# Ordering weight preparation in borrowed ring slots ahead of the product loop in a raw-semaphore CIN and top-MLP kernel

A Trainium2 kernel in raw Bass, reviewed for correctness before it was run.

## The reference

~~~python
import numpy as np
import jax
import jax.numpy as jnp
def _softmax(x, axis=-1):
    return jax.nn.softmax(x, axis=axis)
def _gelu(x):
    return jax.nn.gelu(x, approximate=True)
def _silu(x):
    return jax.nn.silu(x)
def _sigmoid(x):
    return jax.nn.sigmoid(x)
def _layernorm(x, axis=-1, eps=1e-05):
    m = jnp.mean(x, axis=axis, keepdims=True)
    v = jnp.var(x, axis=axis, keepdims=True)
    return (x - m) / jnp.sqrt(v + eps)
def _scatter_add(tgt, idx, src, axis=0):
    return tgt.at[idx].add(src)
def _segment_sum(src, seg, n):
    return jax.ops.segment_sum(src, seg, n)
kernel_name = 'mk_dlrm_tower_d1_rec_r8_7016a3'
def setup_inputs(seed: int=0):
    np.random.seed(seed)
    _w = jnp.asarray
    def _rec_inputs():
        import jax
        import jax.numpy as jnp
        _tk = jax.random.key(seed)
        dense_ctx = jax.random.normal(jax.random.fold_in(_tk, 190), (1024, 16), jnp.float32)
        ids = jnp.stack([jax.random.randint(jax.random.fold_in(_tk, 200 + f), (1024,), 0, v, jnp.int32) for f, v in enumerate([1250, 1000, 12500, 1250, 125000, 12500, 1250, 1250, 1250, 1250, 1000, 1250, 1000, 125000, 1000, 125000, 1250, 1250, 12500, 125000, 12500, 12500, 1250, 1000, 1250, 1000, 1250, 125000, 12500, 1000, 1000, 1000, 12500, 1250, 1250, 125000, 125000, 1250, 1000])], axis=1)
        tbl_0 = 0.05 * jax.random.normal(jax.random.fold_in(_tk, 500 + 0), (1250, 16), jnp.float32)
        tbl_1 = 0.05 * jax.random.normal(jax.random.fold_in(_tk, 500 + 1), (1000, 16), jnp.float32)
        tbl_2 = 0.05 * jax.random.normal(jax.random.fold_in(_tk, 500 + 2), (12500, 16), jnp.float32)
        tbl_3 = 0.05 * jax.random.normal(jax.random.fold_in(_tk, 500 + 3), (1250, 16), jnp.float32)
        tbl_4 = 0.05 * jax.random.normal(jax.random.fold_in(_tk, 500 + 4), (125000, 16), jnp.float32)
        tbl_5 = 0.05 * jax.random.normal(jax.random.fold_in(_tk, 500 + 5), (12500, 16), jnp.float32)
        tbl_6 = 0.05 * jax.random.normal(jax.random.fold_in(_tk, 500 + 6), (1250, 16), jnp.float32)
        tbl_7 = 0.05 * jax.random.normal(jax.random.fold_in(_tk, 500 + 7), (1250, 16), jnp.float32)
        tbl_8 = 0.05 * jax.random.normal(jax.random.fold_in(_tk, 500 + 8), (1250, 16), jnp.float32)
        tbl_9 = 0.05 * jax.random.normal(jax.random.fold_in(_tk, 500 + 9), (1250, 16), jnp.float32)
        tbl_10 = 0.05 * jax.random.normal(jax.random.fold_in(_tk, 500 + 10), (1000, 16), jnp.float32)
        tbl_11 = 0.05 * jax.random.normal(jax.random.fold_in(_tk, 500 + 11), (1250, 16), jnp.float32)
        tbl_12 = 0.05 * jax.random.normal(jax.random.fold_in(_tk, 500 + 12), (1000, 16), jnp.float32)
        tbl_13 = 0.05 * jax.random.normal(jax.random.fold_in(_tk, 500 + 13), (125000, 16), jnp.float32)
        tbl_14 = 0.05 * jax.random.normal(jax.random.fold_in(_tk, 500 + 14), (1000, 16), jnp.float32)
        tbl_15 = 0.05 * jax.random.normal(jax.random.fold_in(_tk, 500 + 15), (125000, 16), jnp.float32)
        tbl_16 = 0.05 * jax.random.normal(jax.random.fold_in(_tk, 500 + 16), (1250, 16), jnp.float32)
        tbl_17 = 0.05 * jax.random.normal(jax.random.fold_in(_tk, 500 + 17), (1250, 16), jnp.float32)
        tbl_18 = 0.05 * jax.random.normal(jax.random.fold_in(_tk, 500 + 18), (12500, 16), jnp.float32)
        tbl_19 = 0.05 * jax.random.normal(jax.random.fold_in(_tk, 500 + 19), (125000, 16), jnp.float32)
        tbl_20 = 0.05 * jax.random.normal(jax.random.fold_in(_tk, 500 + 20), (12500, 16), jnp.float32)
        tbl_21 = 0.05 * jax.random.normal(jax.random.fold_in(_tk, 500 + 21), (12500, 16), jnp.float32)
        tbl_22 = 0.05 * jax.random.normal(jax.random.fold_in(_tk, 500 + 22), (1250, 16), jnp.float32)
        tbl_23 = 0.05 * jax.random.normal(jax.random.fold_in(_tk, 500 + 23), (1000, 16), jnp.float32)
        tbl_24 = 0.05 * jax.random.normal(jax.random.fold_in(_tk, 500 + 24), (1250, 16), jnp.float32)
        tbl_25 = 0.05 * jax.random.normal(jax.random.fold_in(_tk, 500 + 25), (1000, 16), jnp.float32)
        tbl_26 = 0.05 * jax.random.normal(jax.random.fold_in(_tk, 500 + 26), (1250, 16), jnp.float32)
        tbl_27 = 0.05 * jax.random.normal(jax.random.fold_in(_tk, 500 + 27), (125000, 16), jnp.float32)
        tbl_28 = 0.05 * jax.random.normal(jax.random.fold_in(_tk, 500 + 28), (12500, 16), jnp.float32)
        tbl_29 = 0.05 * jax.random.normal(jax.random.fold_in(_tk, 500 + 29), (1000, 16), jnp.float32)
        tbl_30 = 0.05 * jax.random.normal(jax.random.fold_in(_tk, 500 + 30), (1000, 16), jnp.float32)
        tbl_31 = 0.05 * jax.random.normal(jax.random.fold_in(_tk, 500 + 31), (1000, 16), jnp.float32)
        tbl_32 = 0.05 * jax.random.normal(jax.random.fold_in(_tk, 500 + 32), (12500, 16), jnp.float32)
        tbl_33 = 0.05 * jax.random.normal(jax.random.fold_in(_tk, 500 + 33), (1250, 16), jnp.float32)
        tbl_34 = 0.05 * jax.random.normal(jax.random.fold_in(_tk, 500 + 34), (1250, 16), jnp.float32)
        tbl_35 = 0.05 * jax.random.normal(jax.random.fold_in(_tk, 500 + 35), (125000, 16), jnp.float32)
        tbl_36 = 0.05 * jax.random.normal(jax.random.fold_in(_tk, 500 + 36), (125000, 16), jnp.float32)
        tbl_37 = 0.05 * jax.random.normal(jax.random.fold_in(_tk, 500 + 37), (1250, 16), jnp.float32)
        tbl_38 = 0.05 * jax.random.normal(jax.random.fold_in(_tk, 500 + 38), (1000, 16), jnp.float32)
        _rk = jax.random.fold_in(_tk, 7)
        W_top1 = 0.0606339 * jax.random.normal(jax.random.fold_in(_tk, 801), (272, 512), jnp.float32)
        W_top2 = 0.0441942 * jax.random.normal(jax.random.fold_in(_tk, 802), (512, 256), jnp.float32)
        W_top3 = 0.0625 * jax.random.normal(jax.random.fold_in(_tk, 803), (256, 1), jnp.float32)
        b_top1 = jnp.zeros((512,), jnp.float32)
        b_top2 = jnp.zeros((256,), jnp.float32)
        return (dense_ctx, ids, tbl_0, tbl_1, tbl_2, tbl_3, tbl_4, tbl_5, tbl_6, tbl_7, tbl_8, tbl_9, tbl_10, tbl_11, tbl_12, tbl_13, tbl_14, tbl_15, tbl_16, tbl_17, tbl_18, tbl_19, tbl_20, tbl_21, tbl_22, tbl_23, tbl_24, tbl_25, tbl_26, tbl_27, tbl_28, tbl_29, tbl_30, tbl_31, tbl_32, tbl_33, tbl_34, tbl_35, tbl_36, tbl_37, tbl_38, W_top1, b_top1, W_top2, b_top2, W_top3)
    dense_ctx, ids, tbl_0, tbl_1, tbl_2, tbl_3, tbl_4, tbl_5, tbl_6, tbl_7, tbl_8, tbl_9, tbl_10, tbl_11, tbl_12, tbl_13, tbl_14, tbl_15, tbl_16, tbl_17, tbl_18, tbl_19, tbl_20, tbl_21, tbl_22, tbl_23, tbl_24, tbl_25, tbl_26, tbl_27, tbl_28, tbl_29, tbl_30, tbl_31, tbl_32, tbl_33, tbl_34, tbl_35, tbl_36, tbl_37, tbl_38, W_top1, b_top1, W_top2, b_top2, W_top3 = _rec_inputs()
    def _L0_rec_setup():
        import jax, jax.numpy as jnp
        import numpy as np
        B, F0, D = (256, 39, 16)
        LAYER_SIZES = [128, 128, 128]
        key = jax.random.key(seed)
        ks = jax.random.split(key, 1 + 2 * len(LAYER_SIZES))
        inputs = jax.random.normal(ks[0], (B, F0, D), dtype=jnp.float32)
        out = {'inputs': inputs}
        field_nums = [F0]
        for i, size in enumerate(LAYER_SIZES):
            fk = field_nums[-1]
            fan_in = F0 * fk
            scale = np.sqrt(2.0 / (fan_in + size)).astype(np.float32)
            out[f'w{i}'] = jax.random.normal(ks[1 + 2 * i], (F0, fk, size), dtype=jnp.float32) * scale
            out[f'b{i}'] = jnp.zeros((size,), dtype=jnp.float32)
            field_nums.append(size // 2)
        return out
    _L0_rec_all = _L0_rec_setup()
    _L0_rec_in = {k: v for k, v in _L0_rec_all.items() if k in ('w0', 'w1', 'w2', 'b0', 'b1', 'b2')}
    del _L0_rec_all
    return {'dense_ctx': dense_ctx, 'ids': ids, 'tbl_0': tbl_0, 'tbl_1': tbl_1, 'tbl_2': tbl_2, 'tbl_3': tbl_3, 'tbl_4': tbl_4, 'tbl_5': tbl_5, 'tbl_6': tbl_6, 'tbl_7': tbl_7, 'tbl_8': tbl_8, 'tbl_9': tbl_9, 'tbl_10': tbl_10, 'tbl_11': tbl_11, 'tbl_12': tbl_12, 'tbl_13': tbl_13, 'tbl_14': tbl_14, 'tbl_15': tbl_15, 'tbl_16': tbl_16, 'tbl_17': tbl_17, 'tbl_18': tbl_18, 'tbl_19': tbl_19, 'tbl_20': tbl_20, 'tbl_21': tbl_21, 'tbl_22': tbl_22, 'tbl_23': tbl_23, 'tbl_24': tbl_24, 'tbl_25': tbl_25, 'tbl_26': tbl_26, 'tbl_27': tbl_27, 'tbl_28': tbl_28, 'tbl_29': tbl_29, 'tbl_30': tbl_30, 'tbl_31': tbl_31, 'tbl_32': tbl_32, 'tbl_33': tbl_33, 'tbl_34': tbl_34, 'tbl_35': tbl_35, 'tbl_36': tbl_36, 'tbl_37': tbl_37, 'tbl_38': tbl_38, 'W_top1': W_top1, 'b_top1': b_top1, 'W_top2': W_top2, 'b_top2': b_top2, 'W_top3': W_top3, 'L0_rec_w0': _L0_rec_in['w0'], 'L0_rec_w1': _L0_rec_in['w1'], 'L0_rec_w2': _L0_rec_in['w2'], 'L0_rec_b0': _L0_rec_in['b0'], 'L0_rec_b1': _L0_rec_in['b1'], 'L0_rec_b2': _L0_rec_in['b2']}
def reference(dense_ctx, ids, tbl_0, tbl_1, tbl_2, tbl_3, tbl_4, tbl_5, tbl_6, tbl_7, tbl_8, tbl_9, tbl_10, tbl_11, tbl_12, tbl_13, tbl_14, tbl_15, tbl_16, tbl_17, tbl_18, tbl_19, tbl_20, tbl_21, tbl_22, tbl_23, tbl_24, tbl_25, tbl_26, tbl_27, tbl_28, tbl_29, tbl_30, tbl_31, tbl_32, tbl_33, tbl_34, tbl_35, tbl_36, tbl_37, tbl_38, W_top1, b_top1, W_top2, b_top2, W_top3, L0_rec_w0, L0_rec_w1, L0_rec_w2, L0_rec_b0, L0_rec_b1, L0_rec_b2):
    import jax
    import jax.numpy as jnp
    def _L0_rec_ref(inputs, w0, w1, w2, b0, b1, b2):
        import jax, jax.numpy as jnp
        import numpy as np
        B, F0, D = (256, 39, 16)
        LAYER_SIZES = [128, 128, 128]
        x0 = inputs
        xk = inputs
        params = [(w0, b0), (w1, b1), (w2, b2)]
        n_layers = len(params)
        direct = []
        for idx, (W, b) in enumerate(params):
            z = jnp.einsum('bhd,bkd,hks->bsd', x0, xk, W) + b[None, :, None]
            z = jax.nn.relu(z)
            if idx != n_layers - 1:
                half = z.shape[1] // 2
                xk = z[:, :half, :]
                direct.append(z[:, half:, :])
            else:
                direct.append(z)
        logit = jnp.sum(jnp.concatenate(direct, axis=1), axis=-1)
        return logit
    e = jnp.stack([tbl_0[ids[:, 0]], tbl_1[ids[:, 1]], tbl_2[ids[:, 2]], tbl_3[ids[:, 3]], tbl_4[ids[:, 4]], tbl_5[ids[:, 5]], tbl_6[ids[:, 6]], tbl_7[ids[:, 7]], tbl_8[ids[:, 8]], tbl_9[ids[:, 9]], tbl_10[ids[:, 10]], tbl_11[ids[:, 11]], tbl_12[ids[:, 12]], tbl_13[ids[:, 13]], tbl_14[ids[:, 14]], tbl_15[ids[:, 15]], tbl_16[ids[:, 16]], tbl_17[ids[:, 17]], tbl_18[ids[:, 18]], tbl_19[ids[:, 19]], tbl_20[ids[:, 20]], tbl_21[ids[:, 21]], tbl_22[ids[:, 22]], tbl_23[ids[:, 23]], tbl_24[ids[:, 24]], tbl_25[ids[:, 25]], tbl_26[ids[:, 26]], tbl_27[ids[:, 27]], tbl_28[ids[:, 28]], tbl_29[ids[:, 29]], tbl_30[ids[:, 30]], tbl_31[ids[:, 31]], tbl_32[ids[:, 32]], tbl_33[ids[:, 33]], tbl_34[ids[:, 34]], tbl_35[ids[:, 35]], tbl_36[ids[:, 36]], tbl_37[ids[:, 37]], tbl_38[ids[:, 38]]], axis=1)
    z = _L0_rec_ref(e, L0_rec_w0, L0_rec_w1, L0_rec_w2, L0_rec_b0, L0_rec_b1, L0_rec_b2)
    z = z.reshape(z.shape[0], -1)
    h = jnp.concatenate([z, dense_ctx], axis=1)
    h = jnp.maximum(h @ W_top1 + b_top1, 0.0)
    h = jnp.maximum(h @ W_top2 + b_top2, 0.0)
    y = h @ W_top3
    return y
_drawn_inputs = setup_inputs
def setup_inputs(seed=0):
    import zlib
    import numpy as np
    out = dict(_drawn_inputs(seed))
    spreads = {'b_top1': (0.0, 2.0),
     'b_top2': (0.0, 2.0),
     'L0_rec_b0': (0.0, 0.34),
     'L0_rec_b1': (0.0, 0.535),
     'L0_rec_b2': (0.0, 0.8)}
    factors = {'tbl_0': 8.0,
     'tbl_1': 8.0,
     'tbl_2': 8.0,
     'tbl_3': 8.0,
     'tbl_4': 8.0,
     'tbl_5': 8.0,
     'tbl_6': 8.0,
     'tbl_7': 8.0,
     'tbl_8': 8.0,
     'tbl_9': 8.0,
     'tbl_10': 8.0,
     'tbl_11': 8.0,
     'tbl_12': 8.0,
     'tbl_13': 8.0,
     'tbl_14': 8.0,
     'tbl_15': 8.0,
     'tbl_16': 8.0,
     'tbl_17': 8.0,
     'tbl_18': 8.0,
     'tbl_19': 8.0,
     'tbl_20': 8.0,
     'tbl_21': 8.0,
     'tbl_22': 8.0,
     'tbl_23': 8.0,
     'tbl_24': 8.0,
     'tbl_25': 8.0,
     'tbl_26': 8.0,
     'tbl_27': 8.0,
     'tbl_28': 8.0,
     'tbl_29': 8.0,
     'tbl_30': 8.0,
     'tbl_31': 8.0,
     'tbl_32': 8.0,
     'tbl_33': 8.0,
     'tbl_34': 8.0,
     'tbl_35': 8.0,
     'tbl_36': 8.0,
     'tbl_37': 8.0,
     'tbl_38': 8.0,
     'L0_rec_w0': 8.0,
     'L0_rec_w1': 6.24,
     'L0_rec_w2': 4.552,
     'dense_ctx': 8.0}
    for name, (base, spread) in spreads.items():
        noise = np.random.default_rng([zlib.crc32(name.encode()), seed]).standard_normal(out[name].shape)
        drawn = base * np.exp(spread * noise) if base else spread * noise
        out[name] = jnp.asarray(drawn.astype(out[name].dtype))
    for name, factor in factors.items():
        out[name] = (out[name] * factor).astype(out[name].dtype)
    return out
~~~

## The kernel before

This version failed with a data race:

~~~text
RaceCondition: Single-core race (core 0)
WRITE(prod) without proper synchronization with prior op READ(prod) which is DVE instruction #5, but this WRITE is only synchronized with DVE instructions through #2.
Prior Instruction I-459 : DVE TensorTensor wait:S[whi_ready]>=2 out=[dt.float32r@w1_lo_set:[[1536, 128], [1, 1536]]] in=[dt.float32@prod_set:[[8192, 128], [1, 1536]], dt.float32@w1_hi_set:[[1536, 128], [1, 1536]]] op=AluOpType.subtract  update:S[wlo_ready]++1
Current Instruction I-464 : DVE TensorTensor wait:S[rot_loaded]>=48 out=[dt.float32@prod_set:[[8192, 117], [1, 2048]]] in=[dt.float32@x0_rot_set:[[3584, 117], [1, 2048]], dt.float32@ps_set+1536:[[4096, 117], [0, 4], [1, 512]]] op=AluOpType.mult  update:S[prod_ready]++1
~~~

~~~python
from contextlib import ExitStack
import concourse.bass as bass
from concourse import mybir
F32 = mybir.dt.float32
F32R = mybir.dt.float32r
I32 = mybir.dt.int32
ALU = mybir.AluOpType
ACT = mybir.ActivationFunctionType
AX_X = mybir.AxisListType.X
P = 128
FIELDS = 39
DIM = 16
BATCH = 1024
SIZE = 128
HALF = SIZE // 2
TILE = 512
SAMPLES = TILE // DIM
TILES = BATCH // SAMPLES
GROUPS = P // FIELDS
GP = GROUPS * FIELDS
SLOTS = -(-SAMPLES // GROUPS)
LAST_SLOTS = SAMPLES - (GROUPS - 1) * SLOTS
ROTATIONS = FIELDS // 2 + 1
C0 = -(-ROTATIONS // GROUPS)
C0_ROWS = [FIELDS * min(GROUPS, ROTATIONS - GROUPS * c) for c in range(C0)]
C1 = -(-FIELDS // 2)
C1_ROWS = [HALF * min(2, FIELDS - 2 * c) for c in range(C1)]
UNIT = 4
NATIVE, OWN, POOL = range(3)
UNITS0 = [(OWN, 0, 4), (NATIVE, 4, C0)]
UNITS1 = [(POOL, 0, 4), (NATIVE, 12, 16), (OWN, 4, 8), (POOL, 8, 12), (NATIVE, 16, C1)]
SPLIT0 = 4
SPLIT1 = 12
TAKEN0 = [1, 0]
TAKEN1 = [1, 0, 4, 2, 3]
AHEAD = len(UNITS0) + len(UNITS1)
TURN = len(UNITS0) + 2 * len(UNITS1)
AT0, AT2, AT1 = AHEAD, AHEAD + len(UNITS0), AHEAD + len(UNITS0) + len(UNITS1)
ORDER = UNITS0 + UNITS1 + UNITS0 + UNITS1 + UNITS1
ORDER_END = UNITS0 + UNITS1 + UNITS1
RING = 4
POOL_RING = 2
assert TURN % RING == 0
def count(kind, n, t=0, order=ORDER):
    return sum(u[0] == kind for u in order[:n]) + t * sum(u[0] == kind for u in ORDER[AHEAD:])
def count_split(n, t=0, order=ORDER):
    return count(OWN, n, t, order) + count(POOL, n, t, order)
H1 = 512
H2 = 256
CTX = 16
M1 = H1 // P
M2 = H2 // P
BANK = 512
NH = BATCH // BANK
def tower(nc, table, ids, offsets, ctx_t, w0a, w0b, w1, w2, b0, b1, b2, wt1, bt1, wt2, bt2, wt3, out):
    with ExitStack() as ctx:
        def sb(name, shape, dt=F32):
            return ctx.enter_context(nc.sbuf_tensor(name, shape, dt))
        def sem(name):
            return ctx.enter_context(nc.semaphore(name))
        x0_dram = nc.dram_tensor("x0_rows", [TILES, 2 * FIELDS, TILE], F32, kind="Internal").ap()
        ids_sb = sb("ids_sb", [GP, TILES * SLOTS], I32)
        offsets_sb = sb("offsets_sb", [GP, SLOTS], I32)
        rows_sb = sb("rows_sb", [GP, SLOTS], I32)
        gathered = sb("gathered", [GP, SLOTS * DIM])
        x0_rep = sb("x0_rep", [GP, TILE])
        x0_rot = sb("x0_rot", [GP, C0, TILE])
        x0_spread = sb("x0_spread", [P, C1, TILE])
        prod = sb("prod", [P, RING, UNIT, TILE])
        own_hi = sb("own_hi", [P, UNIT, TILE], F32R)
        own_lo = sb("own_lo", [P, UNIT, TILE], F32R)
        pool_hi = sb("pool_hi", [P, POOL_RING, UNIT, TILE], F32R)
        pool_lo = sb("pool_lo", [P, POOL_RING, UNIT, TILE], F32R)
        direct01 = sb("direct01", [P, TILE])
        direct2 = sb("direct2", [P, TILE])
        w0_sb = sb("w0_sb", [GP, C0, SIZE])
        w1_sb = sb("w1_sb", [P, C1 - SPLIT1, SIZE])
        w2_sb = sb("w2_sb", [P, C1 - SPLIT1, SIZE])
        w0_hi = sb("w0_hi", [GP, SPLIT0, SIZE], F32R)
        w0_lo = sb("w0_lo", [GP, SPLIT0, SIZE], F32R)
        w1_hi = sb("w1_hi", [P, SPLIT1, SIZE], F32R)
        w1_lo = sb("w1_lo", [P, SPLIT1, SIZE], F32R)
        w2_hi = sb("w2_hi", [P, SPLIT1, SIZE], F32R)
        w2_lo = sb("w2_lo", [P, SPLIT1, SIZE], F32R)
        b0_sb = sb("b0_sb", [P, 1])
        b1_sb = sb("b1_sb", [P, 1])
        b2_sb = sb("b2_sb", [P, 1])
        z = sb("z", [P, 2, BATCH])
        ctx_sb = sb("ctx_sb", [CTX, BATCH])
        wt1_sb = sb("wt1_sb", [P, 2, H1])
        wt1c_sb = sb("wt1c_sb", [CTX, H1])
        wt2_sb = sb("wt2_sb", [P, M1, H2])
        wt3_sb = sb("wt3_sb", [P, M2])
        bt1_sb = sb("bt1_sb", [P, M1])
        bt2_sb = sb("bt2_sb", [P, M2])
        def staged(slot, rows, chunks):
            return prod[0:rows, slot, :, :].rearrange("p u n -> p (u n)")[:, 0:chunks * SIZE].rearrange(
                "p (c s) -> p c s", s=SIZE)
        w1_staged, w2_staged, w0b_staged = staged(0, P, SPLIT1), staged(1, P, SPLIT1), staged(2, GP, C0)
        spread_flat = x0_spread[:, :, :].rearrange("p c n -> p (c n)")
        h1 = spread_flat[:, 0:M1 * BATCH].rearrange("p (m n) -> p m n", m=M1)
        h2 = spread_flat[:, M1 * BATCH:(M1 + M2) * BATCH].rearrange("p (m n) -> p m n", m=M2)
        y = spread_flat[0:1, (M1 + M2) * BATCH:(M1 + M2 + 1) * BATCH]
        ps = ctx.enter_context(nc.psum_tensor("ps", [P, 8, BANK], F32))
        ps0, ps1, ps2 = (ps[:, i, :] for i in range(3))
        rep_ps = ps[0:GP, 3, :]
        x1 = ps[:, 4, :]
        x2 = ps[:, 5, :]
        ids_loaded = sem("ids_loaded")
        rows_ready = sem("rows_ready")
        rows_seen = sem("rows_seen")
        tile_gathered = sem("tile_gathered")
        x0_written = sem("x0_written")
        rep_loaded = sem("rep_loaded")
        rep_ready = sem("rep_ready")
        rot_loaded = sem("rot_loaded")
        spread_loaded = [sem(f"spread_loaded{i}") for i in range(len(UNITS1))]
        w0_loaded = sem("w0_loaded")
        w0b_loaded = sem("w0b_loaded")
        w0b_zeroed = sem("w0b_zeroed")
        w0_ready = sem("w0_ready")
        w1_loaded = sem("w1_loaded")
        w2_loaded = sem("w2_loaded")
        whi_ready = sem("whi_ready")
        wlo_ready = sem("wlo_ready")
        biases_loaded = sem("biases_loaded")
        top_loaded = sem("top_loaded")
        prod_ready = sem("prod_ready")
        hi_ready = sem("hi_ready")
        own_lo_ready = sem("own_lo_ready")
        pool_lo_ready = sem("pool_lo_ready")
        used = {NATIVE: sem("native_used"), OWN: sem("own_used"), POOL: sem("pool_used")}
        x1_ready = sem("x1_ready")
        x2_ready = sem("x2_ready")
        direct0_ready = sem("direct0_ready")
        direct1_ready = sem("direct1_ready")
        direct2_ready = sem("direct2_ready")
        sum01_done = sem("sum01_done")
        sum2_done = sem("sum2_done")
        h1_done = sem("h1_done")
        h1_ready = sem("h1_ready")
        h2_done = sem("h2_done")
        h2_ready = sem("h2_ready")
        y_done = sem("y_done")
        y_ready = sem("y_ready")
        out_written = sem("out_written")
        block = ctx.enter_context(nc.Block())
        @block.gpsimd
        def _(pool):
            def low_parts(n, t, order=ORDER):
                nth = count(POOL, n, 0, order)
                c = order[n][2] - order[n][1]
                pool.wait_ge(hi_ready, count_split(n + 1, t, order))
                nc.gpsimd.tensor_tensor(pool_lo[:, nth % POOL_RING, 0:c, :], prod[:, n % RING, 0:c, :],
                                        pool_hi[:, nth % POOL_RING, 0:c, :].bitcast(F32), ALU.subtract
                                        ).then_inc(pool_lo_ready, 1)
            def look_up(t):
                nc.gpsimd.tensor_tensor(rows_sb[:], ids_sb[:, bass.ds(t * SLOTS, SLOTS)], offsets_sb[:],
                                        ALU.add).then_inc(rows_ready, 1)
                pool.wait_ge(rows_ready, t + 1)
                pool.sem_inc(rows_seen, 1)
            def gather(first, end):
                for j in range(first, end):
                    nc.gpsimd.indirect_dma_start(
                        gathered[:, DIM * j:DIM * (j + 1)], None, table[:, :],
                        bass.IndirectOffsetOnAxis(ap=rows_sb[:, j:j + 1], axis=0),
                    ).then_inc(tile_gathered, 16)
            pool.wait_ge(ids_loaded, 32)
            look_up(0)
            gather(0, SLOTS)
            pool.wait_ge(x0_written, 16 * 2 * GROUPS)
            look_up(1)
            gather(0, SLOTS)
            low_parts(2, 0)
            low_parts(5, 0)
            with pool.Fori(0, TILES - 2) as t:
                low_parts(AT2, t)
                pool.wait_ge(x0_written, 16 * 2 * GROUPS * (t + 2))
                look_up(t + 2)
                gather(0, 4)
                low_parts(AT2 + 3, t)
                gather(4, 8)
                low_parts(AT1, t)
                gather(8, SLOTS)
                low_parts(AT1 + 3, t)
            low_parts(AT2, TILES - 2)
            low_parts(AT2 + 3, TILES - 2)
            low_parts(AT1, TILES - 2)
            low_parts(AT1 + 3, TILES - 2)
            low_parts(AHEAD, TILES - 1, ORDER_END)
            low_parts(AHEAD + 3, TILES - 1, ORDER_END)
        @block.sync
        def _(sp):
            def group(g):
                return slice(FIELDS * g, FIELDS * (g + 1)), -(-(ROTATIONS - g) // GROUPS)
            sp.dma_start(ids_sb[:], ids).then_inc(ids_loaded, 16)
            sp.dma_start(offsets_sb[:], offsets).then_inc(ids_loaded, 16)
            for g in range(GROUPS):
                rows, n = group(g)
                sp.dma_start(w0_sb[rows, 0:n, :], w0a[g::GROUPS].rearrange("c i s -> i c s")).then_inc(w0_loaded, 16)
            sp.wait_ge(w0b_zeroed, 1)
            for g in range(GROUPS):
                rows, n = group(g)
                first = 1 if g == 0 else 0
                sp.dma_start(w0b_staged[rows, first:n, :],
                             w0b[g + GROUPS * first::GROUPS].rearrange("c i s -> i c s")).then_inc(w0b_loaded, 16)
            for w, w_staged, w_sb, loaded in ((w1, w1_staged, w1_sb, w1_loaded), (w2, w2_staged, w2_sb, w2_loaded)):
                whole = w[0:(C1 - 1) * P, :].rearrange("(c p) s -> p c s", p=P)
                sp.dma_start(w_staged, whole[:, 0:SPLIT1, :]).then_inc(loaded, 16)
                sp.dma_start(w_sb[:, 0:C1 - 1 - SPLIT1, :], whole[:, SPLIT1:, :]).then_inc(loaded, 16)
                sp.dma_start(w_sb[0:HALF, C1 - 1 - SPLIT1, :], w[(C1 - 1) * P:, :]).then_inc(loaded, 16)
            for b, b_sb in ((b0, b0_sb), (b1, b1_sb), (b2, b2_sb)):
                sp.dma_start(b_sb[:], b.rearrange("(s a) -> s a", a=1)).then_inc(biases_loaded, 16)
            def x0_rows(t, first, pattern):
                return bass.AP(tensor=x0_dram.tensor, offset=t * (2 * FIELDS * TILE) + first, ap=pattern)
            def write_x0(t):
                sp.wait_ge(tile_gathered, 16 * SLOTS * (t + 1))
                for r in range(GROUPS):
                    n = DIM * (SLOTS if r < GROUPS - 1 else LAST_SLOTS)
                    for twice in range(2):
                        sp.dma_start(x0_rows(t, twice * FIELDS * TILE + r * SLOTS * DIM, [[TILE, FIELDS], [1, n]]),
                                     gathered[FIELDS * r:FIELDS * (r + 1), 0:n]).then_inc(x0_written, 16)
            def load_rotations(t):
                sp.wait_ge(x0_written, 16 * 2 * GROUPS * (t + 1))
                for g in range(GROUPS):
                    rows, _ = group(g)
                    sp.dma_start(x0_rep[rows, :], x0_rows(t, 0, [[TILE, FIELDS], [1, TILE]])).then_inc(rep_loaded, 16)
                for g in range(GROUPS):
                    rows, n = group(g)
                    sp.dma_start(x0_rot[rows, 0:n, :],
                                 x0_rows(t, g * TILE, [[TILE, FIELDS], [GROUPS * TILE, n], [1, TILE]])
                                 ).then_inc(rot_loaded, 16)
            def load_spread(t, i):
                _, c, end = UNITS1[i]
                for g in range(2):
                    n = min(end, (FIELDS - g + 1) // 2) - c
                    sp.dma_start(x0_spread[HALF * g:HALF * (g + 1), c:c + n, :],
                                 x0_rows(t, (2 * c + g) * TILE, [[0, HALF], [2 * TILE, n], [1, TILE]])
                                 ).then_inc(spread_loaded[i], 16)
            def load_tile(t):
                sp.wait_ge(rep_ready, t + 1)
                sp.wait_ge(prod_ready, t * TURN + (AT1 - TURN))
                load_rotations(t + 1)
                for i in range(len(UNITS1)):
                    sp.wait_ge(prod_ready, t * TURN + (AT2 + i + 1))
                    load_spread(t + 1, i)
            write_x0(0)
            load_rotations(0)
            for i in range(len(UNITS1)):
                load_spread(0, i)
            write_x0(1)
            for dst, src in ((ctx_sb[:], ctx_t),
                             (wt1_sb[:], wt1[0:2 * P, :].rearrange("(c p) n -> p c n", p=P)),
                             (wt1c_sb[:], wt1[2 * P:, :]),
                             (wt2_sb[:], wt2.rearrange("(c p) n -> p c n", p=P)),
                             (wt3_sb[:], wt3), (bt1_sb[:], bt1), (bt2_sb[:], bt2)):
                sp.dma_start(dst, src).then_inc(top_loaded, 16)
            with sp.Fori(0, TILES - 2) as t:
                load_tile(t)
                write_x0(t + 2)
            load_tile(TILES - 2)
            sp.wait_ge(y_ready, NH)
            sp.dma_start(out.rearrange("b a -> a b"), y).then_inc(out_written, 16)
            sp.wait_ge(out_written, 16)
        @block.vector
        def _(dve):
            dve.sem_inc(sum01_done, 1)
            dve.sem_inc(sum2_done, 1)
            nc.vector.memset(w0b_staged[:, 0, :], 0.0).then_inc(w0b_zeroed, 1)
            dve.wait_ge(w0_loaded, 16 * GROUPS)
            dve.wait_ge(w0b_loaded, 16 * GROUPS)
            nc.vector.tensor_tensor(w0_sb[:, 0:C0 - 1, :], w0_sb[:, 0:C0 - 1, :], w0b_staged[:, 0:C0 - 1, :],
                                    ALU.add).then_inc(w0_ready, 1)
            rows = C0_ROWS[C0 - 1]
            nc.vector.tensor_tensor(w0_sb[0:rows, C0 - 1, :], w0_sb[0:rows, C0 - 1, :], w0b_staged[0:rows, C0 - 1, :],
                                    ALU.add).then_inc(w0_ready, 1)
            for i, (w, w_hi, w_lo) in enumerate(((w0_sb[:, 0:SPLIT0, :], w0_hi, w0_lo), (w1_staged, w1_hi, w1_lo),
                                                 (w2_staged, w2_hi, w2_lo))):
                dve.wait_ge(whi_ready, i + 1)
                nc.vector.tensor_tensor(w_lo[:], w, w_hi[:].bitcast(F32), ALU.subtract).then_inc(wlo_ready, 1)
            def products(n, t, order, chunk_rows, left, right):
                if n >= RING:
                    kind = order[n - RING][0]
                    free = {NATIVE: used[NATIVE], OWN: own_lo_ready, POOL: pool_lo_ready}[kind]
                    dve.wait_ge(free, count(kind, n - RING + 1, t, order))
                _, first, end = order[n]
                full = sum(chunk_rows[c] == chunk_rows[0] for c in range(first, end))
                for c, m in ((first, full), (first + full, end - first - full)):
                    if m:
                        rows = chunk_rows[c]
                        last = nc.vector.tensor_tensor(prod[0:rows, n % RING, c - first:c - first + m, :],
                                                       left(rows, c, m), right(rows, c, m), ALU.mult)
                last.then_inc(prod_ready, 1)
            def low_parts(n, t, order, rows):
                c = order[n][2] - order[n][1]
                dve.wait_ge(hi_ready, count_split(n + 1, t, order))
                nc.vector.tensor_tensor(own_lo[0:rows, 0:c, :], prod[0:rows, n % RING, 0:c, :],
                                        own_hi[0:rows, 0:c, :].bitcast(F32), ALU.subtract).then_inc(own_lo_ready, 1)
            def same(x):
                return lambda rows, c, m: x[0:rows, :].unsqueeze(1).to_broadcast([rows, m, TILE])
            def chunks_of(x):
                return lambda rows, c, m: x[0:rows, c:c + m, :]
            def layer0(n, t, tile, order=ORDER):
                dve.wait_ge(rep_ready, tile + 1)
                dve.wait_ge(rot_loaded, 16 * GROUPS * (tile + 1))
                for i in range(len(UNITS0)):
                    products(n + i, t, order, C0_ROWS, chunks_of(x0_rot), same(rep_ps))
                low_parts(n, t, order, GP)
            def layer12(n, t, tile, x, sums, sums_after, order=ORDER):
                for i in range(len(UNITS1)):
                    if x is x1:
                        dve.wait_ge(spread_loaded[i], 32 * (tile + 1))
                    products(n + i, t, order, C1_ROWS, chunks_of(x0_spread), same(x))
                    if i == sums_after:
                        sums(t)
                low_parts(n + 2, t, order, P)
            def sum_dims(z_out, src):
                return nc.vector.tensor_reduce(z_out, src.rearrange("p (b d) -> p b d", d=DIM), AX_X, ALU.add)
            def sum01(t):
                dve.wait_ge(direct0_ready, t + 1)
                dve.wait_ge(direct1_ready, t + 1)
                sum_dims(z[:, 0, bass.ds(t * SAMPLES, SAMPLES)], direct01[:, :]).then_inc(sum01_done, 1)
            def sum2(t):
                dve.wait_ge(direct2_ready, t + 2)
                sum_dims(z[:, 1, bass.ds(t * SAMPLES, SAMPLES)], direct2[:, :]).then_inc(sum2_done, 1)
            layer0(0, 0, 0)
            dve.wait_ge(x1_ready, 2)
            layer12(len(UNITS0), 0, 0, x1, None, None)
            with dve.Fori(0, TILES - 1) as t:
                layer0(AT0, t, t + 1)
                dve.wait_ge(x2_ready, 2 * (t + 1))
                layer12(AT2, t, t, x2, sum01, 1)
                dve.wait_ge(x1_ready, 2 * (t + 2))
                layer12(AT1, t, t + 1, x1, sum2, 3)
            last = TILES - 1
            dve.wait_ge(x2_ready, 2 * TILES)
            layer12(AHEAD, last, last, x2, sum01, 1, ORDER_END)
            sum2(last)
            for n in range(NH):
                dve.wait_ge(y_done, n + 1)
                nc.vector.tensor_copy(y[:, BANK * n:BANK * (n + 1)], ps[0:1, n, :]).then_inc(y_ready, 1)
        @block.tensor
        def _(pe):
            def layer(n, t, chunk_rows, taken, native_w, native_first, w_hi, w_lo, out_ps, order=ORDER):
                begun = False
                for i in taken:
                    kind, first, end = order[n + i]
                    if kind == NATIVE:
                        pe.wait_ge(prod_ready, n + i + 1 + t * TURN)
                    elif kind == OWN:
                        pe.wait_ge(own_lo_ready, count(OWN, n + i + 1, t, order))
                    else:
                        pe.wait_ge(pool_lo_ready, count(POOL, n + i + 1, t, order))
                    nth = count(POOL, n + i, 0, order) % POOL_RING
                    for c in range(first, end):
                        rows = slice(0, chunk_rows[c])
                        stop = i == taken[-1] and c == end - 1
                        if kind == NATIVE:
                            mm = nc.tensor.matmul(out_ps, native_w[rows, c - native_first, :],
                                                  prod[rows, (n + i) % RING, c - first, :],
                                                  start=not begun, stop=stop)
                        else:
                            hi, lo = ((own_hi[rows, c - first, :], own_lo[rows, c - first, :]) if kind == OWN else
                                      (pool_hi[rows, nth, c - first, :], pool_lo[rows, nth, c - first, :]))
                            nc.tensor.matmul(out_ps, w_hi[rows, c, :], lo, start=not begun, stop=False)
                            nc.tensor.matmul(out_ps, w_lo[rows, c, :], hi, start=False, stop=False)
                            mm = nc.tensor.matmul(out_ps, w_hi[rows, c, :], hi, start=False, stop=stop)
                        begun = True
                    mm.then_inc(used[kind], 1)
            def layer0(n, t):
                layer(n, t, C0_ROWS, TAKEN0, w0_sb, 0, w0_hi, w0_lo, ps0)
            def layer1(n, t):
                layer(n, t, C1_ROWS, TAKEN1, w1_sb, SPLIT1, w1_hi, w1_lo, ps1)
            def layer2(n, t, order=ORDER):
                layer(n, t, C1_ROWS, TAKEN1, w2_sb, SPLIT1, w2_hi, w2_lo, ps2, order)
            pe.wait_ge(w0_ready, 2)
            pe.wait_ge(wlo_ready, 3)
            layer0(0, 0)
            pe.wait_ge(w1_loaded, 48)
            layer1(len(UNITS0), 0)
            pe.wait_ge(w2_loaded, 48)
            with pe.Fori(0, TILES - 1) as t:
                pe.wait_ge(direct0_ready, t + 1)
                layer0(AT0, t)
                pe.wait_ge(direct2_ready, t + 1)
                layer2(AT2, t)
                pe.wait_ge(direct1_ready, t + 1)
                layer1(AT1, t)
            pe.wait_ge(direct2_ready, TILES)
            layer2(AHEAD, TILES - 1, ORDER_END)
            pe.wait_ge(top_loaded, 16 * 7)
            pe.wait_ge(direct2_ready, TILES + 1)
            pe.wait_ge(sum01_done, TILES + 1)
            pe.wait_ge(sum2_done, TILES + 1)
            for n in range(NH):
                cols = slice(BANK * n, BANK * (n + 1))
                for m in range(M1):
                    outs = slice(P * m, P * (m + 1))
                    nc.tensor.matmul(ps[:, M1 * n + m, :], wt1_sb[:, 0, outs], z[:, 0, cols], start=True, stop=False)
                    nc.tensor.matmul(ps[:, M1 * n + m, :], wt1_sb[:, 1, outs], z[:, 1, cols], start=False, stop=False)
                    nc.tensor.matmul(ps[:, M1 * n + m, :], wt1c_sb[:, outs], ctx_sb[:, cols],
                                     start=False, stop=True).then_inc(h1_done, 1)
            for n in range(NH):
                for m in range(M2):
                    pe.wait_ge(h1_ready, M1 * (n + 1))
                    for c in range(M1):
                        mm = nc.tensor.matmul(ps[:, M1 * n + m, :], wt2_sb[:, c, P * m:P * (m + 1)],
                                              h1[:, c, BANK * n:BANK * (n + 1)], start=(c == 0), stop=(c == M1 - 1))
                    mm.then_inc(h2_done, 1)
            for n in range(NH):
                pe.wait_ge(h2_ready, M2 * (n + 1))
                for c in range(M2):
                    mm = nc.tensor.matmul(ps[0:1, n, :], wt3_sb[:, c:c + 1], h2[:, c, BANK * n:BANK * (n + 1)],
                                          start=(c == 0), stop=(c == M2 - 1))
                mm.then_inc(y_done, 1)
        @block.scalar
        def _(act):
            def relu(dst, src, bias):
                return nc.scalar.activation(dst, src, ACT.Relu, bias=bias)
            def copy(dst, src):
                return nc.scalar.activation(dst, src, ACT.Copy)
            LOW, HIGH = slice(0, HALF), slice(HALF, SIZE)
            def high_parts(n, t, order=ORDER, rows=P):
                kind, first, end = order[n]
                act.wait_ge(prod_ready, n + 1 + t * TURN)
                ring = 1 if kind == OWN else POOL_RING
                if count(kind, n, 0, order) >= ring:
                    act.wait_ge(used[kind], count(kind, n + 1, t, order) - ring)
                hi = own_hi if kind == OWN else pool_hi[:, count(POOL, n, 0, order) % POOL_RING, :, :]
                copy(hi[0:rows, 0:end - first, :], prod[0:rows, n % RING, 0:end - first, :]).then_inc(hi_ready, 1)
            def copy_rep(tile):
                act.wait_ge(rep_loaded, 16 * GROUPS * (tile + 1))
                copy(rep_ps, x0_rep[:, :]).then_inc(rep_ready, 1)
            def split_outputs(tile, out_ps, bias, x, x_ready, direct, direct_ready):
                for half in (LOW, HIGH):
                    relu(x[half, :], out_ps[LOW, :], bias[LOW, :]).then_inc(x_ready, 1)
                act.wait_ge(sum01_done, tile + 1)
                relu(direct, out_ps[HIGH, :], bias[HIGH, :]).then_inc(direct_ready, 1)
            def outputs0(n, t, tile):
                act.wait_ge(used[OWN], count(OWN, n + len(UNITS0), t))
                split_outputs(tile, ps0, b0_sb, x1, x1_ready, direct01[LOW, :], direct0_ready)
            def outputs1(n, t, tile):
                act.wait_ge(used[POOL], count(POOL, n + len(UNITS1), t))
                split_outputs(tile, ps1, b1_sb, x2, x2_ready, direct01[HIGH, :], direct1_ready)
            def outputs2(n, t, order=ORDER):
                act.wait_ge(used[POOL], count(POOL, n + len(UNITS1), t, order))
                act.wait_ge(sum2_done, t + 1)
                relu(direct2[:, :], ps2, b2_sb[:, :]).then_inc(direct2_ready, 1)
            act.sem_inc(direct2_ready, 1)
            act.wait_ge(w0_ready, 1)
            copy(w0_hi[:], w0_sb[:, 0:SPLIT0, :]).then_inc(whi_ready, 1)
            act.wait_ge(w1_loaded, 48)
            copy(w1_hi[:], w1_staged).then_inc(whi_ready, 1)
            act.wait_ge(w2_loaded, 48)
            copy(w2_hi[:], w2_staged).then_inc(whi_ready, 1)
            act.wait_ge(biases_loaded, 16 * 3)
            n1 = len(UNITS0)
            copy_rep(0)
            high_parts(0, 0, rows=GP)
            outputs0(0, 0, 0)
            for i in (0, 2, 3):
                high_parts(n1 + i, 0)
            with act.Fori(0, TILES - 1) as t:
                copy_rep(t + 1)
                high_parts(AT0, t, rows=GP)
                outputs1(AT1 - TURN, t, t)
                high_parts(AT2, t)
                outputs0(AT0, t, t + 1)
                high_parts(AT2 + 2, t)
                high_parts(AT2 + 3, t)
                high_parts(AT1, t)
                outputs2(AT2, t)
                high_parts(AT1 + 2, t)
                high_parts(AT1 + 3, t)
            last = TILES - 1
            outputs1(AT1 - TURN, last, last)
            for i in (0, 2, 3):
                high_parts(AHEAD + i, last, ORDER_END)
            outputs2(AHEAD, last, ORDER_END)
            act.wait_ge(top_loaded, 16 * 7)
            for n in range(NH):
                for m in range(M1):
                    act.wait_ge(h1_done, M1 * n + m + 1)
                    relu(h1[:, m, BANK * n:BANK * (n + 1)], ps[:, M1 * n + m, :], bt1_sb[:, m:m + 1]).then_inc(h1_ready, 1)
            for n in range(NH):
                for m in range(M2):
                    act.wait_ge(h2_done, M2 * n + m + 1)
                    relu(h2[:, m, BANK * n:BANK * (n + 1)], ps[:, M1 * n + m, :], bt2_sb[:, m:m + 1]).then_inc(h2_ready, 1)
def kernel(**inputs):
    import numpy as np
    import concourse.bacc as bacc
    from concourse.bass_utils import run_bass_kernel_spmd
    a = {k: np.asarray(v) for k, v in inputs.items()}
    tables = [a[f"tbl_{f}"] for f in range(FIELDS)]
    starts = np.cumsum([0] + [t.shape[0] for t in tables[:-1]]).astype(np.int32)
    sample = np.minimum(np.arange(GROUPS)[:, None] * SLOTS + np.arange(SLOTS)[None, :], SAMPLES - 1)
    ids = a["ids"].reshape(TILES, SAMPLES, FIELDS)[:, sample, :]
    ids = ids.transpose(1, 3, 0, 2).reshape(GP, TILES * SLOTS)
    offsets = np.broadcast_to(np.tile(starts, GROUPS)[:, None], (GP, SLOTS))
    i = np.arange(FIELDS)[None, :]
    k = (i + np.arange(ROTATIONS)[:, None]) % FIELDS
    w0 = a["L0_rec_w0"]
    host = {
        "table": np.concatenate(tables, axis=0),
        "ids": ids, "offsets": offsets,
        "ctx_t": a["dense_ctx"].T,
        "w0a": w0[i, k], "w0b": w0[k, i],
        "w1": a["L0_rec_w1"].reshape(FIELDS * HALF, SIZE),
        "w2": a["L0_rec_w2"].reshape(FIELDS * HALF, SIZE),
        "b0": a["L0_rec_b0"], "b1": a["L0_rec_b1"], "b2": a["L0_rec_b2"],
        "wt1": a["W_top1"], "bt1": a["b_top1"].reshape(M1, P).T,
        "wt2": a["W_top2"], "bt2": a["b_top2"].reshape(M2, P).T,
        "wt3": a["W_top3"].reshape(M2, P).T,
    }
    host = {k_: np.ascontiguousarray(v) for k_, v in host.items()}
    nc = bacc.Bacc("TRN2", target_bir_lowering=False, num_devices=1)
    args = [nc.dram_tensor(k_, v.shape, mybir.dt.from_np(v.dtype), kind="ExternalInput").ap() for k_, v in host.items()]
    args.append(nc.dram_tensor("out", (BATCH, 1), F32, kind="ExternalOutput").ap())
    tower(nc, *args)
    result = run_bass_kernel_spmd(nc, [host], core_ids=[0])
    return result.results[0]["out"]
~~~

## The change

The kernel gathers 39 embedding rows per sample, runs three cross-interaction layers over 32 tiles of 32 samples, and finishes with a three-layer MLP. To save SBUF, chunks of `w1` and `w2` and the transposed half of `w0` are staged in slots 0 to 2 of the `prod` ring, the first two while they are split into high and low float32r parts, the third while it is added into `w0_sb`. The change makes the Vector engine wait for its own three low-part subtractions before it writes the first products into the ring. Steady-state work is then handed between five engines by counted semaphores.

~~~diff
--- before.py
+++ after.py
@@ -277,8 +277,9 @@
             for i, (w, w_hi, w_lo) in enumerate(((w0_sb[:, 0:SPLIT0, :], w0_hi, w0_lo), (w1_staged, w1_hi, w1_lo),
                                                  (w2_staged, w2_hi, w2_lo))):
                 dve.wait_ge(whi_ready, i + 1)
                 nc.vector.tensor_tensor(w_lo[:], w, w_hi[:].bitcast(F32), ALU.subtract).then_inc(wlo_ready, 1)
+            dve.wait_ge(wlo_ready, 3)
             def products(n, t, order, chunk_rows, left, right):
                 if n >= RING:
                     kind = order[n - RING][0]
                     free = {NATIVE: used[NATIVE], OWN: own_lo_ready, POOL: pool_lo_ready}[kind]
~~~

## The check

The check is the build for the chip, then a run in the instruction-level simulator with its race detector on. The run must end, and the outputs must be finite and agree with the reference within bounds. The ways it can end:

A. it passes
B. a data race: two accesses to the same memory (SBUF, PSUM or DRAM) that nothing orders, a PSUM bank conflict among them
C. a semaphore race: a wait that different increments can meet, or an increment or clear that is not ordered with a wait and can change what the wait sees
D. deadlock or hang: instructions wait on each other for ever, whether the build finds the cycle, the simulator stops, or the run times out
E. NaN or inf turns up in an output or on the way
F. wrong values: finite, but they differ from the reference by more than the check allows
G. a read of memory that was never written or still holds another tile's data, or an access out of bounds
H. the build refuses the kernel: no space, an operand or instruction that the hardware rules do not allow, or a check of the builder such as low-precision accumulation
I. the chip stops the program with an error

## The review, before the run

**Staging in `prod` (the changed area).** `w1_staged`, `w2_staged` and `w0b_staged` are views of slots 0, 1 and 2.
- Writers are DMAs and one memset. The memset is ordered before the `w0b` DMAs by `w0b_zeroed`.
- The ACT copies that read slots 0 and 1 are covered by `dve.wait_ge(whi_ready, i + 1)`, up to 3.
- The Vector readers are the two adds (slot 2) and the `w1`/`w2` subtractions. The earlier report shows that program order alone does not satisfy the detector on one engine.
- `dve.wait_ge(wlo_ready, 3)` names the last of six Vector instructions, so memset, adds and subtractions are all covered. Units 0 to 2, which skip the `n >= RING` wait, are safe.
- There is no self-deadlock: all three increments come from instructions already issued.

**`prod` ring in steady state.** The order has 12 units per turn, `TURN % RING == 0`, and the kinds at 2..6 equal those at 14..18, so `count(kind, n, t)` is periodic.
- NATIVE slots are freed by `used[NATIVE]`. PE takes units 1 then 4, the order in which DVE makes them.
- OWN slots are freed by `own_lo_ready`, itself after `hi_ready`. POOL slots are freed by `pool_lo_ready`, also after `hi_ready`. Both cover the ACT read.

**High and low buffers.** ACT waits `used[kind] >= count - ring`. Unit 14 (pool slot 0) waits for 3+4t, which is unit 9 consumed; unit 17 waits for 4+4t, unit 12. Four POOL units a turn keep parity. ACT issues high parts 0, 2, 4, 5, then 7, 9, 11, 12, 14, 16, 17, matching `count_split`.

**PSUM.**
- Banks 0 to 2: PE rewrites them after `direct0_ready`, `direct1_ready` and `direct2_ready`.
- Bank 3: `copy_rep(t+1)` follows `rep_loaded`, whose DMA follows `prod_ready >= 12t+2`, past layer 0 of tile t.
- Bank 4: `outputs0` waits for `used[OWN]`, which descends from a Vector instruction after all earlier `x1` reads.
- Bank 5: `outputs1` waits for `used[POOL] >= 2+4t`, which descends from unit 17 of the previous turn, past the layer 2 reads.
- The MLP reuses banks only after `direct2_ready`, `sum01_done` and `sum2_done` reach 33, which is 1+32 each.

**DMA buffers.** `x0_spread` chunks reload after unit 9+i of the same turn. `x0_rot` and `x0_rep` reload after layer 0 and `rep_ready`. `gathered` and `rows_sb` are reused after `x0_written` reaches 96 per finished tile. Each shared DMA semaphore is waited at a full total, and the next tile's DMAs are issued after that total.

**Deadlock.** DVE unit 18 needs Pool unit 14, which needs ACT `high_parts(14)`, issued before `outputs2`. `sum2(t)` follows unit 17 and needs `outputs2(t)`, which needs PE units 9 to 13, all already produced. `outputs0` needs `sum01(t)`, which needs the earlier `outputs1`. In the tail, `hi_ready` is 4+217=221 before the last layer, and the first wait is 222. No cycle found.

**Tail aliasing.** `h1`, `h2` and `y` take 7168 of 10240 elements of `x0_spread`. ACT writes after `h1_done`, which follows `sum2_done`, so all products have finished. The DVE write of `y` follows `y_done`, which has the same ancestry.

**Shapes and values.** The 20 rotations of 39 fields cover each pair once, with the transposed diagonal zeroed. Chunk 6 uses 78 rows and chunk 19 uses 64, on both the writing and reading sides, so unwritten rows stay unread. The three-term float32r product keeps the leading error terms. The order of `z` matches the reference concatenation.

**Build.** The earlier version reached simulation, and one wait adds no operand or space.

**Least trusted.** `sem_inc` primes `sum01_done`, `sum2_done` and `direct2_ready` beside completion increments of the same engine. The first waits can be met only by the primes, since the later increments depend on them. The long transitive chains through DMA come second.

A 82%, B 7%, C 3%, D 2%, E 1%, F 3%, G 1%, H 1%, I 0%.

Forecast: A

## The result

The version passed the check.

## Why

**The changed place.** The earlier version fixes what was missing. Its report pairs `w1_lo`'s subtraction, a READ of `prod`, with a later WRITE of `prod` on the same Vector engine. It says the write was "only synchronized with DVE instructions through #2".

Counting from one, the Vector instructions ahead of the products are the memset (1), two adds (2, 3) and three subtractions (4, 5, 6). Number 5 is therefore the `w1` subtraction, as reported. The bound "through #2" fits one chain: ACT waits `w0_ready` for 1, the first add, and Vector then waits on `whi_ready`. No earlier wait covered numbers 3 to 6.

`dve.wait_ge(wlo_ready, 3)` names the completion of number 6, and its increments come one each from 4, 5 and 6. All three are already issued, so the engine cannot block itself. The shown diff is this one line, and the check went from a race to a pass.

**Which units needed it.** `RING` is 4, so units 0 to 3 skip the `n >= RING` wait.
- Unit 0 rewrites slot 0 (`w1_staged`), and unit 1 rewrites slot 1 (`w2_staged`). Only these rely on the new line.
- Unit 2 rewrites slot 2 (`w0b_staged`), but comes after `dve.wait_ge(x1_ready, 2)`. That descends from PE, which waits `w0_ready` for 2 and `wlo_ready` for 3.
- Slot 3 is never staged.

A wait for 2 would leave the `w2` subtraction open against unit 1. The same wait placed before the subtractions would never be met. Both are not run.

**Ring reuse.** A slot is freed by `used[NATIVE]`, `own_lo_ready` or `pool_lo_ready`. In the loop, units 7 to 10 look back at 3 to 6. Those have the same kinds as units 15 to 18 of the previous trip, so `count(kind, n, t)` keeps naming the right consumer. A PE order that took unit 4 of a layer before unit 1 would make `used[NATIVE]` free the wrong slot (not run); `TAKEN1` takes 1 first.

**High and low buffers.** `act.wait_ge(used[kind], count(kind, n + 1, t, order) - ring)` guards the rewrite. For unit 14 it asks for 5+4t-2, which is 3+4t. At t=0 that is the third POOL unit in PE's order, unit 9, the previous user of the same pool slot. Four POOL units a turn keep the two slots in step.

**PSUM.** PE rewrites banks 0 to 2 only after `direct0_ready`, `direct1_ready` and `direct2_ready`. Bank 3 is rewritten after new `rep_loaded` counts. Their DMAs wait for `prod_ready` at 12t+2, while layer 0 of tile t ends at 2 for t=0 and at 12t-3 afterwards.

**Primed semaphores.** `sum01_done` and `sum2_done` reach 1+32=33, which PE waits for as `TILES + 1`. `direct2_ready` reaches 33 likewise. Losing a prime would stop ACT or PE at its first wait on that semaphore (not run).

**Not settled.** The pass covers the whole kernel. It does not show which of the other waits are necessary, nor what margin the values had.

## On a chip

The pass rests on the simulator's ordering and float32r models, and no chip run is shown for either. The Trainium skill, "VectorE: DVE Perf Modes", reports a trn2 bug in which high-rate semaphore increments from one engine can deadlock another; this kernel has frequent completion increments from several engines, and nothing shown tests that.

## The review in hindsight

The deciding step was right: "`dve.wait_ge(wlo_ready, 3)` names the last of six Vector instructions, so memset, adds and subtractions are all covered." It took from the earlier report that one engine's program order is not enough. It then checked both that the wait value covers the last reader and that the waiter cannot block itself.

One statement could have been sharper. "Units 0 to 2, which skip the `n >= RING` wait" is true: these are the units on staged slots, and unit 3, which skips the wait too, writes slot 3, which is never staged. It does not say that `x1_ready` already ordered unit 2 through PE's waits on `w0_ready` and `wlo_ready`. This does not change the conclusion. Naming units 0 and 1 as the only ones in need would have given a sharper test of whether the line sits early enough.

The other chains were worked with numbers that recount correctly, among them 3+4t for unit 14, 12t+2 for the rotations, and 221 against 222 in the tail.

## What to carry to other kernels

When a ring buffer is borrowed as staging space, the first trips through the ring usually skip the reuse wait, so list every staged access on every engine and, for each, find the wait that orders it before the overwrite. The detector did not accept program order on the Vector engine between a read and a later overwrite; the version with a wait covering that reader's completion increment passed the check. Check that the awaited count covers the last reader on each engine, and that every counted increment made by the waiting engine itself is issued before the wait.
